# Forward DFT tables cut from six to four, the Q spectra from five matmul groups to four, with row 0 handled in the Q·conj(K) products on VectorE

A Trainium2 kernel in raw Bass, reviewed for correctness before it was run.

## The reference

~~~python
import numpy as np
import jax
import jax.numpy as jnp
def _softmax(x, axis=-1):
    return jax.nn.softmax(x, axis=axis)
def _gelu(x):
    return jax.nn.gelu(x, approximate=True)
def _silu(x):
    return jax.nn.silu(x)
def _sigmoid(x):
    return jax.nn.sigmoid(x)
def _layernorm(x, axis=-1, eps=1e-05):
    m = jnp.mean(x, axis=axis, keepdims=True)
    v = jnp.var(x, axis=axis, keepdims=True)
    return (x - m) / jnp.sqrt(v + eps)
def _scatter_add(tgt, idx, src, axis=0):
    return tgt.at[idx].add(src)
def _segment_sum(src, seg, n):
    return jax.ops.segment_sum(src, seg, n)
kernel_name = 'mk_flamingo_gated_d1_seqx_r2_bb7289'
def setup_inputs(seed: int=0):
    np.random.seed(seed)
    _w = jnp.asarray
    def _rec_inputs():
        import jax
        import jax.numpy as jnp
        _rk = jax.random.key(seed)
        x = -0.000125 + 0.9999 * jax.random.normal(jax.random.fold_in(_rk, 1), (8, 512, 2048), jnp.float32)
        _lenS = 512 - jax.random.randint(jax.random.fold_in(_rk, 7), (8,), 0, max(1, 512 // 4) + 1, jnp.int32)
        _lenS2 = 512 - jax.random.randint(jax.random.fold_in(_rk, 8), (8,), 0, max(1, 512 // 4) + 1, jnp.int32)
        _ctx_4096P = jax.random.normal(jax.random.fold_in(_rk, 11), (8, 16, 2048), jnp.float32)
        _ctx_4096c = jax.random.dirichlet(jax.random.fold_in(_rk, 511), 0.3 * jnp.ones((16,), jnp.float32), (8, 512))
        _ctx_4096t = jnp.einsum('bsk,bkd->bsd', _ctx_4096c, _ctx_4096P)
        _ctx_4096t = _ctx_4096t * jax.lax.rsqrt(jnp.mean(jnp.square(_ctx_4096t)) + 1e-12) * 0.953939
        ctx_4096 = -1.52775e-05 + 0.999936 * (_ctx_4096t + 0.3 * jax.random.normal(jax.random.fold_in(_rk, 611), (8, 512, 2048), jnp.float32))
        _g = jax.random.normal(jax.random.fold_in(_rk, 9001), (2, 1), jnp.float32)
        _g = jnp.sign(_g) * jnp.maximum(jnp.abs(_g), 1.0) + (_g == 0) * 1.0
        g_xattn = _g[0]
        g_ffn = _g[1]
        return (x, ctx_4096, g_xattn, g_ffn)
    x, ctx_4096, g_xattn, g_ffn = _rec_inputs()
    def _L0_xattn_setup():
        import jax, jax.numpy as jnp
        import numpy as np
        H = 8
        C = 2
        def _autocorrelation(Q, K, V):
            B, L, D = Q.shape
            d = D // H
            q = Q.reshape(B, L, H, d).transpose(0, 2, 1, 3)
            k = K.reshape(B, L, H, d).transpose(0, 2, 1, 3)
            v = V.reshape(B, L, H, d).transpose(0, 2, 1, 3)
            qf = jnp.fft.fft(q, axis=2)
            kf = jnp.fft.fft(k, axis=2)
            corr = jnp.fft.ifft(qf * jnp.conj(kf), axis=2).real
            topk = int(C * np.log(L))
            w, idx = jax.lax.top_k(corr.transpose(0, 1, 3, 2), topk)
            w = jax.nn.softmax(w, axis=-1)
            pos = jnp.arange(L)[:, None]
            out = jnp.zeros_like(v)
            for i in range(topk):
                g = jnp.minimum(idx[:, :, None, :, i] + pos, L - 1)
                out = out + w[:, :, None, :, i] * jnp.take_along_axis(v, g, axis=2)
            return out.transpose(0, 2, 1, 3).reshape(B, L, D)
        key = jax.random.key(seed)
        k1, k2, k3 = jax.random.split(key, 3)
        B, L, D = (16, 256, 2048)
        Q = jax.random.normal(k1, (B, L, D), dtype=jnp.float32)
        K = jax.random.normal(k2, (B, L, D), dtype=jnp.float32)
        V = jax.random.normal(k3, (B, L, D), dtype=jnp.float32)
        return {'Q': Q, 'K': K, 'V': V}
    _L0_xattn_all = _L0_xattn_setup()
    _L0_xattn_in = {k: v for k, v in _L0_xattn_all.items() if k in ()}
    del _L0_xattn_all
    def _L0_ffn_setup():
        import jax, jax.numpy as jnp
        import numpy as np
        B, S, D, O, E, R = (4, 1024, 2048, 2048, 8, 16)
        SCALING = 32.0 / 16.0
        MAX_THRESHOLD = 0.125
        key = jax.random.key(seed)
        ks = jax.random.split(key, 8)
        return {'x': jax.random.normal(ks[0], (B, S, D), jnp.float32), 'W_base': jax.random.normal(ks[1], (O, D), jnp.float32) * (1.0 / np.sqrt(D)), 'b_base': jax.random.normal(ks[2], (O,), jnp.float32) * 0.02, 'W_gate': jax.random.normal(ks[3], (E, D), jnp.float32) * (1.0 / np.sqrt(D)), 'W_thr': jax.random.normal(ks[4], (D,), jnp.float32) * (1.0 / np.sqrt(D)), 'b_thr': jax.random.normal(ks[5], (1,), jnp.float32) * 0.02, 'A_w': jax.random.normal(ks[6], (E, R, D), jnp.float32) * (1.0 / np.sqrt(D)), 'B_w': jax.random.normal(ks[7], (E, O, R), jnp.float32) * (1.0 / np.sqrt(R))}
    _L0_ffn_all = _L0_ffn_setup()
    _L0_ffn_in = {k: v for k, v in _L0_ffn_all.items() if k in ('W_base', 'b_base', 'W_gate', 'W_thr', 'b_thr', 'A_w', 'B_w')}
    del _L0_ffn_all
    return {'x': x, 'ctx_4096': ctx_4096, 'g_xattn': g_xattn, 'g_ffn': g_ffn, 'L0_ffn_W_base': _L0_ffn_in['W_base'], 'L0_ffn_b_base': _L0_ffn_in['b_base'], 'L0_ffn_W_gate': _L0_ffn_in['W_gate'], 'L0_ffn_W_thr': _L0_ffn_in['W_thr'], 'L0_ffn_b_thr': _L0_ffn_in['b_thr'], 'L0_ffn_A_w': _L0_ffn_in['A_w'], 'L0_ffn_B_w': _L0_ffn_in['B_w']}
def reference(x, ctx_4096, g_xattn, g_ffn, L0_ffn_W_base, L0_ffn_b_base, L0_ffn_W_gate, L0_ffn_W_thr, L0_ffn_b_thr, L0_ffn_A_w, L0_ffn_B_w):
    import jax
    import jax.numpy as jnp
    def _L0_xattn_ref(Q, K, V):
        import jax, jax.numpy as jnp
        import numpy as np
        H = 8
        C = 2
        def _autocorrelation(Q, K, V):
            B, L, D = Q.shape
            d = D // H
            q = Q.reshape(B, L, H, d).transpose(0, 2, 1, 3)
            k = K.reshape(B, L, H, d).transpose(0, 2, 1, 3)
            v = V.reshape(B, L, H, d).transpose(0, 2, 1, 3)
            qf = jnp.fft.fft(q, axis=2)
            kf = jnp.fft.fft(k, axis=2)
            corr = jnp.fft.ifft(qf * jnp.conj(kf), axis=2).real
            topk = int(C * np.log(L))
            w, idx = jax.lax.top_k(corr.transpose(0, 1, 3, 2), topk)
            w = jax.nn.softmax(w, axis=-1)
            pos = jnp.arange(L)[:, None]
            out = jnp.zeros_like(v)
            for i in range(topk):
                g = jnp.minimum(idx[:, :, None, :, i] + pos, L - 1)
                out = out + w[:, :, None, :, i] * jnp.take_along_axis(v, g, axis=2)
            return out.transpose(0, 2, 1, 3).reshape(B, L, D)
        return _autocorrelation(Q, K, V)
    def _L0_ffn_ref(x, W_base, b_base, W_gate, W_thr, b_thr, A_w, B_w):
        import jax, jax.numpy as jnp
        import numpy as np
        B, S, D, O, E, R = (4, 1024, 2048, 2048, 8, 16)
        SCALING = 32.0 / 16.0
        MAX_THRESHOLD = 0.125
        base = jnp.einsum('bsd,od->bso', x, W_base) + b_base
        xf = x.reshape(-1, D)
        gate = jax.nn.softmax(xf @ W_gate.T, axis=-1)
        thr = jax.nn.sigmoid(xf @ W_thr + b_thr[0]) * MAX_THRESHOLD
        adapted = gate - thr[:, None]
        selected = (adapted >= 0).astype(x.dtype)
        w = adapted * selected
        wsum = jnp.sum(w, axis=-1, keepdims=True)
        wsum = jnp.where(wsum == 0, jnp.ones_like(wsum), wsum)
        w = w / wsum
        h = jnp.einsum('nd,erd->ner', xf, A_w)
        moe = jnp.einsum('ner,ne,eor->no', h, w, B_w) * SCALING
        return base + moe.reshape(base.shape)
    x = x + jnp.tanh(g_xattn[0]) * _L0_xattn_ref(_layernorm(x, axis=-1), ctx_4096, ctx_4096)
    x = x + jnp.tanh(g_ffn[0]) * _L0_ffn_ref(_layernorm(x, axis=-1), L0_ffn_W_base, L0_ffn_b_base, L0_ffn_W_gate, L0_ffn_W_thr, L0_ffn_b_thr, L0_ffn_A_w, L0_ffn_B_w)
    return x
_drawn_inputs = setup_inputs
def setup_inputs(seed=0):
    import zlib
    import numpy as np
    out = dict(_drawn_inputs(seed))
    spreads = {}
    factors = {'L0_ffn_b_base': 5.933}
    for name, (base, spread) in spreads.items():
        noise = np.random.default_rng([zlib.crc32(name.encode()), seed]).standard_normal(out[name].shape)
        drawn = base * np.exp(spread * noise) if base else spread * noise
        out[name] = jnp.asarray(drawn.astype(out[name].dtype))
    for name, factor in factors.items():
        out[name] = (out[name] * factor).astype(out[name].dtype)
    return out
~~~

## The kernel before

This version passed the check below.

Parts that the change does not touch are left out, as marked.

~~~python
import concourse.bass as bass
from concourse import mybir
from contextlib import ExitStack
import numpy as np
B, L, D = 8, 512, 2048
C = 512
HALF = L // 2
TT = L // 128
NCH = D // C
STEPS = B * NCH
CT = C // 128
TOPK = int(2 * np.log(L))
EPS = 1e-5
ROWS = B * L // 128
E, R = 8, 16
KD = D // 128
NG = E * R + E + 1
SCALING = 2.0
MAX_THRESHOLD = 0.125
N_SCALE, W_SCALE = 16.0, 64.0
ER, EI, EIZ, ERZM, OR, OI = range(6)
FWD = 6 * 2 * 128
INV = 4 * HALF
T_SCALE = 16.0
P_SCALE = 1.0 / L
V_SCALE = P_SCALE / T_SCALE
def split16(a):
    hi = a.astype(np.float16)
    return np.stack([hi, (a - hi).astype(np.float16)], axis=1)
def dft_tables():
    t = np.arange(HALF)[:, None].astype(np.float64)
    g = np.arange(128)[None, :].astype(np.float64)
    even, odd = 2 * np.pi * g * t / HALF, 2 * np.pi * (2 * g + 1) * t / L
    nyquist = np.cos(np.pi * t[:, 0])
    er, eiz, o_r, oi = np.cos(even), -np.sin(even), np.cos(odd), -np.sin(odd)
    ei, erzm = eiz.copy(), er.copy()
    ei[:, 0], erzm[:, 0] = nyquist, -nyquist
    fwd = np.stack([er, ei, eiz, erzm, o_r, oi])
    fwd = fwd.reshape(6, 2, 128, 128).transpose(2, 0, 1, 3).reshape(128, FWD)
    ier, iei, ior, ioi = 2 * er.T / L, 2 * eiz.T / L, 2 * o_r.T / L, 2 * oi.T / L
    ier[0] /= 2
    iei[0] = nyquist / L
    inv = np.stack([ier, ior, iei, ioi], axis=1).reshape(128, INV)
    exact = np.concatenate([inv, np.eye(128)], axis=1).astype(np.float32)
    halves = np.concatenate([split16(fwd * T_SCALE).reshape(128, -1), split16(inv * (L * T_SCALE)).reshape(128, -1)], axis=1)
    return exact, halves
def newton(dve, step, done, sqrt_done, sqrt_n, var, std, tmp, mean, scale, bias, factor):
    ALU = mybir.AluOpType
    dve.wait_ge(sqrt_done, sqrt_n)
    dve.reciprocal(scale[:, :], std[:, :]).then_inc(step, 1)
    dve.wait_ge(step, done + 1)
    dve.tensor_tensor(tmp[:, :], scale[:, :], scale[:, :], ALU.mult).then_inc(step, 1)
    dve.wait_ge(step, done + 2)
    dve.tensor_tensor(tmp[:, :], tmp[:, :], var[:, :], ALU.mult).then_inc(step, 1)
    dve.wait_ge(step, done + 3)
    dve.tensor_scalar(tmp[:, :], tmp[:, :], -0.5 * factor, 1.5 * factor, ALU.mult, ALU.add).then_inc(step, 1)
    dve.wait_ge(step, done + 4)
    dve.tensor_tensor(scale[:, :], scale[:, :], tmp[:, :], ALU.mult).then_inc(step, 1)
    dve.wait_ge(step, done + 5)
    dve.scalar_tensor_tensor(out=bias[:, :], in0=mean, scalar=-1.0, in1=scale[:, :],
                             op0=ALU.mult, op1=ALU.mult).then_inc(step, 1)
def flamingo_kernel(nc, x, ctx_v, g_xattn, g_ffn, w_base, b_base, w_gate, w_thr, b_thr, a_w, b_w,
                    tables, tables16, out):
    f32, f16 = mybir.dt.float32, mybir.dt.float16
    ALU, ACT, AX = mybir.AluOpType, mybir.ActivationFunctionType, mybir.AxisListType
    ds = bass.ds
    x2 = nc.dram_tensor("x2_scratch", (B, L, D), f32, kind="Internal").ap()
# ... lines 68 to 74 left out
    with whole:
        def sem(name):
            return whole.enter_context(nc.semaphore(name))
        def keep(name, shape, dt=f32):
            return whole.enter_context(nc.sbuf_tensor(name, shape, dt))
# ... lines 80 to 83 left out
        bank = [whole.enter_context(nc.psum_tensor(f"bank{n}", [128, 512], f32)) for n in range(8)]
        b_loaded = sem("b_loaded")
        ident_loaded, gates_loaded, gates_ready = sem("ident_loaded"), sem("gates_loaded"), sem("gates_ready")
        with ExitStack() as s:
            def sb(name, shape, dt=f32):
                return s.enter_context(nc.sbuf_tensor(name, shape, dt))
            def both(t):
                return t[:, :].bitcast(f16).rearrange("p (h a c) -> p h a c", h=2, a=4)
            def four(t):
                return t[:, :].rearrange("p (a c) -> p a c", a=4)
            table = sb("table", [128, INV])
            table16 = sb("table16", [128, 2 * (FWD + INV)], f16)
            inv = table[:, :].rearrange("p (a q) -> p a q", a=4)
            fwd16 = table16[:, 0:2 * FWD].rearrange("p (h a j g) -> p h a j g", h=2, a=6, j=2)
            inv16 = table16[:, 2 * FWD:2 * (FWD + INV)].rearrange("p (h a q) -> p h a q", h=2, a=4)
            xt_mem = sb("xt", [128, TT * C])
            xt, q16 = four(xt_mem), both(xt_mem)
            qf = sb("qf", [128, TT, C])
            vt_mem = sb("vt", [128, TT * C])
            vt, k16 = four(vt_mem), both(vt_mem)
            v_last = sb("v_last", [128, C])
            kf = sb("kf", [128, TT, C])
            v16 = sb("v16", [128, 2, 2, C], f16)
            spec_v1 = sb("spec_v1", [128, 2, 4, C])
            spec_v = sb("spec_v", [128, 2, 4, C])
            prod_a = sb("prod_a", [128, 4, C])
            prod_b_mem = sb("prod_b", [128, 4 * C])
            prod_b, p16 = four(prod_b_mem), both(prod_b_mem)
            halves = sb("halves", [128, CT, C])
            corr = sb("corr", [128, CT, C])
            top = sb("top", [128, CT, 16])
            neg_max, w_sum, w_inv = sb("neg_max", [128, CT]), sb("w_sum", [128, CT]), sb("w_inv", [128, CT])
            w16 = sb("w16", [128, 2, TT, C], f16)
            spec_w = sb("spec_w", [128, 2, 5, C])
            spec_o = sb("spec_o", [128, 2, 4, C])
            term = sb("term", [128, 4, 2, C])
            eiz_scale = sb("eiz_scale", [128, 1])
            xres = sb("xres", [128, TT, C])
            xstat = sb("xstat", [128, TT, C])
            x_stats = sb("x_stats", [128, TT, NCH, 6])
            mv, var, std, tmp = sb("mv", [128, TT, 2]), sb("var", [128, TT]), sb("std", [128, TT]), sb("tmp", [128, TT])
            ln1_scale, ln1_bias = sb("ln1_scale", [128, TT]), sb("ln1_bias", [128, TT])
            v_dc = sb("v_dc", [1, C])
            dc_factor = sb("dc_factor", [1, 128])
            early = [prod_a[:, :, :], halves[:, :, :], corr[:, :, :], xres[:, :, :]]
            front, back = bank[0:3], bank[3:7]
            table16_loaded, table_loaded, dc_factor_set = sem("table16_loaded"), sem("table_loaded"), sem("dc_factor_set")
            x_loaded, v_loaded, v_last_loaded = sem("x_loaded"), sem("v_loaded"), sem("v_last_loaded")
            v_hi_made, v_lo_made, q_hi_made, q_lo_made = sem("v_hi_made"), sem("v_lo_made"), sem("q_hi_made"), sem("q_lo_made")
            p_hi_made, p_lo_made, w_lo_made = sem("p_hi_made"), sem("p_lo_made"), sem("w_lo_made")
            res_loaded, dc_loaded, x2_stored = sem("res_loaded"), sem("dc_loaded"), sem("x2_stored")
            early_loaded = [sem(f"early_loaded{n}") for n in range(NCH)]
            xstat_loaded, xstat_used = sem("xstat_loaded"), sem("xstat_used")
            ln1_var, ln1_sqrt, ln1_ready = sem("ln1_var"), sem("ln1_sqrt"), sem("ln1_ready")
            mv_made, ln1_step = sem("mv_made"), sem("ln1_step")
            x_normed, q_folded, v_shifted, k_folded = sem("x_normed"), sem("q_folded"), sem("v_shifted"), sem("k_folded")
            q_made, q_used, v_made, v_copied = sem("q_made"), sem("q_used"), sem("v_made"), sem("v_copied")
            prod_made, corr_made, halves_copied = sem("prod_made"), sem("corr_made"), sem("halves_copied")
            corr_ready, top_ready, exp_made, w_made, w_scaled = (sem("corr_ready"), sem("top_ready"), sem("exp_made"),
                                                                 sem("w_made"), sem("w_scaled"))
            w_turned, w_copied, wspec_made, wspec_copied = (sem("w_turned"), sem("w_copied"), sem("wspec_made"),
                                                            sem("wspec_copied"))
            term_made, term_added, dc_added, out_made, out_used = (sem("term_made"), sem("term_added"), sem("dc_added"),
                                                                   sem("out_made"), sem("out_used"))
            block = s.enter_context(nc.Block())
            LOOP, TURN = (2, STEPS - 6), NCH
            def least(i):
                return i if isinstance(i, int) else LOOP[0]
            def most(i):
                return i if isinstance(i, int) else LOOP[1] - 1
            def steps(eng, step):
                for i in range(LOOP[0]):
                    step(i, i % 2, i % NCH)
                with eng.Fori(0, (LOOP[1] - LOOP[0]) // TURN) as m:
                    for u in range(LOOP[0], LOOP[0] + TURN):
                        step(TURN * m + u, u % 2, u % NCH)
                for i in range(LOOP[1], STEPS + 1):
                    step(i, i % 2, i % NCH)
            OUT_ORDER = [2, 3, 0, 1]
            W_TABLES = [ER, EI, OR, OI]
            V_TABLES = [ER, OR, EI, OI]
            Q_TABLES = [ER, EIZ, ERZM, OR, OI]
            @block.sync
            def _(sp):
                def load_v(i):
                    if least(i) >= 1:
                        sp.wait_ge(v_made, 8 * i)
                    b, c = i // NCH, (i % NCH) * C
                    sp.nop(nofuse=True)
                    sp.dma_start(vt, v_t[b, :, :, ds(c, C)]).then_inc(v_loaded, 16)
                    sp.dma_start(v_last[:, :], ctx_v[b, L - 1:L, ds(c, C)].to_broadcast([128, C]))\
                      .then_inc(v_last_loaded, 16)
                def load_x(i):
                    if least(i) >= 1:
                        sp.wait_ge(q_made, 5 * i)
                    b, c = i // NCH, (i % NCH) * C
                    sp.nop(nofuse=True)
                    sp.dma_start(xt, x_t[b, :, :, ds(c, C)]).then_inc(x_loaded, 16)
                def load_res(i):
                    if least(i) >= 1:
                        sp.wait_ge(x2_stored, 16 * i)
                    b, c = i // NCH, (i % NCH) * C
                    sp.nop(nofuse=True)
                    sp.dma_start(xres[:, :, :], x_t[b, :, :, ds(c, C)]).then_inc(res_loaded, 16)
# ... lines 188 to 199 left out
                load_v(0)
                sp.dma_start(table16[:, :], tables16).then_inc(table16_loaded, 16)
                for n in range(NCH):
                    sp.dma_start(early[n], x_t[0, :, :, n * C:(n + 1) * C]).then_inc(early_loaded[n], 16)
# ... lines 204 to 227 left out
            def _(pe):
                def times3(to, weights, data, start, stop):
                    pe.matmul(to, weights[0], data[0], start=start, stop=False)
                    pe.matmul(to, weights[0], data[1], start=False, stop=False)
                    return pe.matmul(to, weights[1], data[0], start=False, stop=stop)
                def forward(to, tab, data):
                    for j in range(2):
                        mm = times3(to, [fwd16[:, h, tab, j, :] for h in range(2)], [data(h, j) for h in range(2)],
                                    j == 0, j == 1)
                    return mm
                def v_spectra(i):
                    for n in range(8):
                        if n < 4:
                            if least(i) >= 1:
                                pe.wait_ge(halves_copied, 4 * (i - 1) + n + 1)
                            if n == 0:
                                pe.wait_ge(v_lo_made, 3 * (i + 1))
                        else:
                            pe.wait_ge(v_copied, 8 * i + n - 3)
                        tab = V_TABLES[n % 4]
                        fold = 2 if tab >= OR else 0
                        forward(back[n % 4][:, :], tab,
                                (lambda h, j: k16[:, h, fold + j, :]) if n < 4 else (lambda h, j: v16[:, h, j, :]))\
                            .then_inc(v_made, 1)
                def q_spectra(i, first, last):
                    for n in range(first, last):
                        if n >= 3:
                            pe.wait_ge(q_used, 5 * i + n - 2)
                        elif least(i) >= 2:
                            pe.wait_ge(wspec_copied, 8 * (i - 1))
                        elif i == 1:
                            pe.wait_ge(q_used, 5)
                        if n == 0:
                            pe.wait_ge(q_lo_made, 2 * i + 1)
                        if n == 3:
                            pe.wait_ge(q_lo_made, 2 * i + 2)
                        tab = Q_TABLES[n]
                        fold = 2 if tab >= OR else 0
                        forward(front[n % 3][:, :], tab, lambda h, j: q16[:, h, fold + j, :]).then_inc(q_made, 1)
                def turn_w(c):
                    for j in range(TT):
                        if least(c) >= 1:
                            pe.wait_ge(out_used, 4 * (c - 1) + j + 1)
                        else:
                            pe.wait_ge(v_copied, 8 + 4 + j + 1)
                        for ct in range(CT):
                            if j == 0:
                                pe.wait_ge(w_scaled, 4 * c + ct + 1)
                            mm = pe.transpose(back[j][:, ct * 128:(ct + 1) * 128], corr[:, ct, j * 128:(j + 1) * 128],
                                              ident[:, :])
                        mm.then_inc(w_turned, 1)
                def w_spectra(c):
                    for k in range(8):
                        y, tab = k // 4, W_TABLES[k % 4]
                        if k >= 3:
                            pe.wait_ge(wspec_copied, 8 * c + k - 2)
                        elif most(c) + 1 < STEPS:
                            pe.wait_ge(q_used, 5 * (c + 1) + k + 3)
                        else:
                            pe.wait_ge(wspec_copied, 8 * c)
                        if k % 4 == 0:
                            pe.wait_ge(w_lo_made, 4 * c + 2 * y + 2)
                        forward(front[(5 + k) % 3][:, :], tab, lambda h, j: w16[:, h, 2 * y + j, :]).then_inc(wspec_made, 1)
                def correlate(i):
                    pe.wait_ge(p_lo_made, 2 * (i + 1))
                    for ct in range(CT):
                        if least(i) >= 1:
                            pe.wait_ge(w_lo_made, 4 * (i - 1) + ct + 1)
                        else:
                            pe.wait_ge(v_copied, 4 + ct + 1)
                        for o in range(2):
                            for k in range(2):
                                slot = o + 2 * k
                                mm = times3(back[ct][:, o * HALF:(o + 1) * HALF],
                                            [p16[:, h, slot, ct * 128:(ct + 1) * 128] for h in range(2)],
                                            [inv16[:, h, slot, :] for h in range(2)], k == 0, k == 1)
                        mm.then_inc(corr_made, 1)
                def out_tiles(c):
                    for j in range(TT):
                        if most(c) + 2 < STEPS:
                            pe.wait_ge(v_copied, 8 * (c + 2) + 4 + j + 1)
                        elif c + 2 == STEPS:
                            pe.wait_ge(halves_copied, 4 * (c + 1) + j + 1)
                        else:
                            pe.wait_ge(w_lo_made, 4 * c + j + 1)
                        if j == 0:
# ... lines 314 to 316 left out
                        h, p = OUT_ORDER[j] // 2, OUT_ORDER[j] % 2
                        for slot in range(4):
                            mm = pe.matmul(back[j][:, :], inv[:, slot, p * 128:(p + 1) * 128], spec_o[:, h, slot, :],
                                           start=(slot == 0), stop=(slot == 3))
                        mm.then_inc(out_made, 1)
                pe.wait_ge(table16_loaded, 16)
                v_spectra(0)
                pe.wait_ge(table_loaded, 16)
                pe.wait_ge(ident_loaded, 16)
                def step(i, par, phase):
                    if most(i) < STEPS:
                        q_spectra(i, 0, 3)
                    if least(i) >= 1:
                        turn_w(i - 1)
                    if most(i) < STEPS:
                        q_spectra(i, 3, 5)
                    if least(i) >= 1:
                        w_spectra(i - 1)
                    if most(i) < STEPS:
                        correlate(i)
                    if most(i) + 1 < STEPS:
                        v_spectra(i + 1)
                    if least(i) >= 1:
                        out_tiles(i - 1)
                steps(pe, step)
            @block.scalar
            def _(act):
# ... lines 344 to 349 left out
                def copy_v(i, par, first=0, last=8):
                    for n in range(first, last):
                        if n % 4 == 0 and least(i) >= 2:
                            act.wait_ge(term_made, 12 * (i - 2) + (4 if n == 0 else 12))
                        act.wait_ge(v_made, 8 * i + n + 1)
                        to = (spec_v if n < 4 else spec_v1)[:, par, n % 4, :]
                        act.activation(to, back[n % 4][:, :], ACT.Copy, scale=V_SCALE / T_SCALE).then_inc(v_copied, 1)
                def high_v(i):
                    act.wait_ge(v_shifted, 4 * i + 2)
# ... lines 359 to 366 left out
                def high_p(i):
                    act.wait_ge(prod_made, 2 * (i + 1))
                    for f in (0, 2):
                        act.activation(p16[:, 0, f:f + 2, :], prod_a[:, f:f + 2, :], ACT.Copy).then_inc(p_hi_made, 1)
                def copy_w(c):
                    if least(c) >= 1:
                        act.wait_ge(wspec_made, 8 * c)
                    for j in range(TT):
                        act.wait_ge(w_turned, 4 * c + j + 1)
                        act.activation(w16[:, 0, j, :], back[j][:, :], ACT.Copy).then_inc(w_copied, 1)
                def copy_wspec(c, first, last):
                    if first == 0 and least(c) >= 1:
                        act.wait_ge(term_made, 12 * c)
                    for k in range(first, last):
                        y, tab, view = k // 4, W_TABLES[k % 4], front[(5 + k) % 3]
                        act.wait_ge(wspec_made, 8 * c + k + 1)
                        if tab == EI:
                            act.wait_ge(wspec_copied, 8 * c + k)
                            act.activation(spec_w[0:1, y, 1, :], view[0:1, :], ACT.Copy, scale=1.0 / (V_SCALE * T_SCALE))
                            op = act.activation(spec_w[:, y, 3, :], view[:, :], ACT.Copy, scale=eiz_scale[:, :])
                        else:
                            for slot in {ER: (1, 0), OR: (2,), OI: (4,)}[tab]:
                                op = act.activation(spec_w[:, y, slot, :], view[:, :], ACT.Copy,
                                                    scale=1.0 / (V_SCALE * T_SCALE))
                        op.then_inc(wspec_copied, 1)
# ... lines 392 to 407 left out
                def deviation(b):
                    act.wait_ge(ln1_var, b + 1)
                    act.activation(std[:, :], var[:, :], ACT.Sqrt).then_inc(ln1_sqrt, 1)
                high_v(0)
                deviation(0)
                copy_v(0, 0, 0, 4)
                normalise(0)
                copy_v(0, 0, 4, 8)
                high_q(0)
                act.wait_ge(dc_factor_set, 3)
                act.wait_ge(gates_loaded, 32)
                act.activation(gates[:, :], gates_raw[:, :], ACT.Tanh).then_inc(gates_ready, 1)
                def step(i, par, phase):
                    if least(i) >= 1:
                        copy_w(i - 1)
                    if most(i) + 1 < STEPS:
                        high_v(i + 1)
                    if least(i) >= 1:
                        copy_wspec(i - 1, 0, 4)
# ... lines 427 to 430 left out
                    if most(i) + 1 < STEPS:
                        normalise(i + 1)
                    if phase == NCH - 2 and most(i) + NCH < STEPS:
                        deviation(i // NCH + 1)
                    if most(i) < STEPS:
# ... lines 436 to 440 left out
                    if most(i) < STEPS:
                        exponentials(i)
                    if least(i) >= 1 and most(i) + 1 < STEPS:
                        high_q(i + 1)
                    if most(i) < STEPS:
                        scale_w(i)
                steps(act, step)
            @block.vector
            def _(dve):
                def q_times_k(i, par, first, last):
                    if first == 0:
                        dve.wait_ge(v_copied, 8 * i + 4)
                        if least(i) >= 1:
                            dve.wait_ge(corr_made, 4 * i)
                    k = spec_v[:, par]
                    uses = [[(prod_a, 0, 0)], [(prod_b, 0, 2), (prod_a, 2, 0)], [(prod_b, 2, 2)],
                            [(prod_a, 1, 1), (prod_b, 3, 3)], [(prod_b, 1, 3), (prod_a, 3, 1)]]
                    for n in range(first, last):
                        dve.wait_ge(q_made, 5 * i + n + 1)
                        for to, slot, kslot in uses[n]:
                            op = dve.tensor_tensor(to[:, slot, :], front[n % 3][:, :], k[:, kslot, :], ALU.mult)
                        op.then_inc(q_used, 1)
                def low_w(c):
                    if least(c) >= 1:
                        dve.wait_ge(wspec_made, 8 * c)
                    for j in range(TT):
                        dve.wait_ge(w_copied, 4 * c + j + 1)
                        dve.tensor_tensor(w16[:, 1, j, :], back[j][:, :], w16[:, 0, j, :], ALU.subtract)\
                           .then_inc(w_lo_made, 1)
                def low_v(i):
# ... lines 471 to 485 left out
                def v_times_w(c, par, first, last):
# ... lines 487 to 500 left out
                    for n, (to, a, w) in list(enumerate(todo))[first:last]:
                        if n == 8:
                            dve.wait_ge(wspec_copied, 8 * c + 8)
                        if to is None:
# ... lines 505 to 507 left out
                            t += 1
                        dve.tensor_tensor(to, a, w, ALU.mult).then_inc(term_made, 1)
                def largest(i):
                    if least(i) >= 1:
# ... lines 512 to 523 left out
                    dve.wait_ge(corr_ready, base + 12)
                    dve.tensor_scalar(neg_max[:, :], top[:, :, 0], -1.0, None, ALU.mult).then_inc(top_ready, 1)
                    for ct in range(CT):
                        dve.match_replace(prod_a[:, ct, :], top[:, ct, 0:8], corr[:, ct, :], -3.0e38)\
                           .then_inc(corr_ready, 1)
                    for ct in range(CT):
                        dve.wait_ge(corr_ready, base + 12 + ct + 1)
                        dve.nop(nofuse=True)
                        dve.max(top[:, ct, 8:16], prod_a[:, ct, :]).then_inc(corr_ready, 1)
                def select(i):
                    for ct in range(CT):
# ... lines 535 to 541 left out
                def residual(c):
                    dve.wait_ge(res_loaded, 16 * (c + 1))
                    for j in range(TT):
                        t = OUT_ORDER[j]
                        dve.wait_ge(out_made, 4 * c + j + 1)
                        dve.scalar_tensor_tensor(out=xres[:, t, :], in0=back[j][:, :], scalar=gates[:, 0:1],
                                                 in1=xres[:, t, :], op0=ALU.mult, op1=ALU.add).then_inc(out_used, 1)
                def take_stats(n, chunk, early_from=None):
                    if early_from is not None:
                        dve.wait_ge(early_loaded[chunk], 16)
                    else:
                        dve.wait_ge(xstat_loaded, 16 * (n - NCH + 1))
                    x_from = xstat[:, :, :] if early_from is None else early_from
                    for t in range(TT):
                        op = dve.bn_stats(x_stats[:, t, chunk, :], x_from[:, t, :])
# ... lines 557 to 566 left out
                    newton(dve, ln1_step, 6 * b, ln1_sqrt, b + 1, var, std, tmp, mv[:, :, 0], ln1_scale, ln1_bias, 1.0)
                    dve.wait_ge(ln1_step, 6 * (b + 1))
                    dve.tensor_copy(tmp[:, :], ln1_bias[:, :]).then_inc(ln1_ready, 1)
                def step(i, par, phase):
                    if most(i) < STEPS:
                        q_times_k(i, par, 0, 3)
                    if least(i) >= 1:
                        low_w(i - 1)
                    if most(i) < STEPS:
                        q_times_k(i, par, 3, 5)
                    more = most(i) + NCH + 1 < STEPS
                    if most(i) + 1 < STEPS:
                        low_v(i + 1)
                    if more:
                        take_stats(i + NCH + 1, (phase + 1) % NCH)
                    if more and phase == NCH - 2:
                        variance(i // NCH + 1)
                    if least(i) >= 1:
                        v_times_w(i - 1, 1 - par, 0, 2)
# ... lines 586 to 591 left out
                    if most(i) < STEPS:
                        largest(i)
                        select(i)
                    if least(i) >= 1 and most(i) + 1 < STEPS:
                        low_q(i + 1)
                    if least(i) >= 1:
                        residual(i - 1)
                    if more and phase == NCH - 2:
                        dve.wait_ge(x_normed, 4 * (i + 2))
                        scales(i // NCH + 1)
                for n in range(NCH):
                    if n == 2:
                        low_v(0)
                    take_stats(n, n, early[n])
                variance(0)
                scales(0)
                low_q(0)
                dve.wait_ge(gates_ready, 1)
                take_stats(NCH, 0)
                steps(dve, step)
            @block.gpsimd
            def _(pool):
                def prepare_v(i):
                    pool.wait_ge(v_loaded, 16 * (i + 1))
                    pool.wait_ge(v_last_loaded, 16 * (i + 1))
                    if least(i) >= 1:
                        pool.wait_ge(v_lo_made, 3 * i)
                    for t in (2, 3, 0, 1):
# ... lines 620 to 622 left out
                    for j in range(4):
                        pool.tensor_tensor(kf[:, j, :], vt[:, j % 2, :], vt[:, 2 + j % 2, :],
                                           ALU.add if j < 2 else ALU.subtract).then_inc(k_folded, 1)
                def low_v1(i):
                    pool.wait_ge(v_hi_made, 3 * i + 1)
                    pool.tensor_tensor(v16[:, 1, :, :], vt[:, 2:4, :], v16[:, 0, :, :], ALU.subtract).then_inc(v_lo_made, 1)
                def fold_q(i):
                    if least(i) >= 1:
                        pool.wait_ge(q_lo_made, 2 * i)
                    pool.wait_ge(x_normed, 4 * (i + 1))
                    for j in range(4):
                        pool.tensor_tensor(qf[:, j, :], xt[:, j % 2, :], xt[:, 2 + j % 2, :],
                                           ALU.add if j < 2 else ALU.subtract).then_inc(q_folded, 1)
                def sum_qk(i):
                    pool.wait_ge(q_used, 5 * (i + 1))
                    pool.tensor_tensor(prod_a[:, 0:2, :], prod_a[:, 0:2, :], prod_b[:, 0:2, :], ALU.add)\
                        .then_inc(prod_made, 1)
                    pool.tensor_tensor(prod_a[:, 2:4, :], prod_a[:, 2:4, :], prod_b[:, 2:4, :], ALU.subtract)\
                        .then_inc(prod_made, 1)
                def sum_vw(c):
                    o1r, o1i, o0r, o0i = spec_o[:, 1, 0:2, :], spec_o[:, 1, 2:4, :], spec_o[:, 0, 0:2, :], spec_o[:, 0, 2:4, :]
                    todo = [(o0r, ALU.add, 2, 0), (o0i, ALU.subtract, 4, 0), (o1r, ALU.add, 6, 0),
                            (o1i, ALU.subtract, 8, 0), (o0r, ALU.add, 9, 1), (o0i, ALU.add, 10, 2),
                            (o0r, ALU.add, 11, 5), (o0i, ALU.subtract, 12, 6)]
                    pool.wait_ge(dc_loaded, 16 * (c + 1))
                    dc_row = v_dc[:, :].rearrange("p (a c) -> p a c", c=128)
                    pool.tensor_tensor(dc_row, dc_row, dc_factor[:, :].rearrange("p (a c) -> p a c", a=1).to_broadcast([1, CT, 128]),
                                       ALU.mult).then_inc(dc_added, 1)
                    dc_at = {3: 1, 7: 0}
                    for t, (to, sign, made, own) in enumerate(todo):
                        pool.wait_ge(term_made, 12 * c + made)
                        if own:
                            pool.wait_ge(term_added, 8 * c + own)
                        pool.tensor_tensor(to, to, term[:, t % 4], sign).then_inc(term_added, 1)
                        if t in dc_at:
                            if t == 3:
                                pool.wait_ge(dc_added, 3 * c + 1)
                            pool.wait_ge(term_added, 8 * c + t + 1)
                            dc = spec_o[0:1, dc_at[t], 0, :]
                            pool.tensor_tensor(dc, dc, v_dc[:, :], ALU.add).then_inc(dc_added, 1)
                pool.memset(dc_factor[:, :], float(L)).then_inc(dc_factor_set, 1)
                pool.memset(eiz_scale[:, :], 1.0 / (V_SCALE * T_SCALE)).then_inc(dc_factor_set, 1)
                pool.wait_ge(dc_factor_set, 2)
                pool.memset(eiz_scale[0:1, :], 0.0).then_inc(dc_factor_set, 1)
                prepare_v(0)
                low_v1(0)
                fold_q(0)
                def step(i, par, phase):
                    if most(i) + 1 < STEPS:
                        prepare_v(i + 1)
                        low_v1(i + 1)
                    if most(i) < STEPS:
# ... lines 675 to 680 left out
        with ExitStack() as s:
            def sb(name, shape, dt=f32):
                return s.enter_context(nc.sbuf_tensor(name, shape, dt))
# ... lines 684 to 704 left out
            NW = D // 128
            JOBS = NW + 3
            EARLY = 4
            DESCALE = 1.0 / (N_SCALE * W_SCALE)
# ... lines 709 to 734 left out
            FLOOP = (2, ROWS - 2)
# ... lines 736 to 747 left out
            with nc.Block() as block:
                @block.sync
                def _(sp):
# ... lines 751 to 753 left out
                    for m in range(JOBS - 1):
# ... lines 755 to 758 left out
                        if n <= NW:
                            sp.dma_start(to, w_base[m * 128:(m + 1) * 128, :]).then_inc(loaded, 16)
                        elif n == NW + 1:
                            sp.dma_start(to, a_w.rearrange("e r d -> (e r) d")).then_inc(loaded, 16)
                        else:
                            sp.dma_start(to[0:E, :], w_gate).then_inc(loaded, 16)
                            sp.dma_start(to[E:E + 1, :], w_thr.rearrange("(a n) -> a n", a=1)).then_inc(loaded, 16)
                        if m == 2:
                            x2_first()
# ... lines 768 to 787 left out
                def _(pe):
                    for n in range(JOBS):
                        if n == 0:
                            pe.wait_ge(b_loaded, 16 * E)
                        else:
                            m = n - 1
                            pe.wait_ge(row_loaded[m % 4], 16 * (m // 4 + 1) + (16 if n == JOBS - 1 else 0))
                        rows, source = (128 if n <= NW + 1 else E + 1), (weight_row(n) if n else norm)
                        for q in range(4):
# ... lines 797 to 915 left out
                def _(dve):
# ... lines 917 to 974 left out
                    def finish(i, par):
                        dve.wait_ge(bias_added, i + 1)
                        for o in range(4):
                            cols = slice(o * 512, (o + 1) * 512)
                            dve.wait_ge(dense_made, 4 * i + o + 1)
                            dve.scalar_tensor_tensor(out=row[:, par, cols], in0=dense[o][:, :], scalar=out_gate[:, :],
                                                     in1=row[:, par, cols], op0=ALU.mult, op1=ALU.add).then_inc(out_ready, 1)
                    def step(i, par):
                        gating(i)
# ... lines 984 to 997 left out
                    dve.wait_ge(small_loaded, 32)
                    dve.tensor_scalar(bias[:, :], bias[:, :], gates[:, 1:2], None, ALU.mult).then_inc(bias_ready, 1)
                    dve.tensor_scalar(out_gate[:, :], gates[:, 1:2], DESCALE, None, ALU.mult).then_inc(bias_ready, 1)
                    dve.tensor_scalar(thr_b[:, :], thr_b[:, :], -1.0, None, ALU.mult).then_inc(bias_ready, 1)
                    turned_lo(0, 0, 4)
                    tiles(dve, step)
# ... lines 1004 to 1012 left out
_INS = ['x', 'ctx_4096', 'g_xattn', 'g_ffn', 'L0_ffn_W_base', 'L0_ffn_b_base', 'L0_ffn_W_gate', 'L0_ffn_W_thr',
        'L0_ffn_b_thr', 'L0_ffn_A_w', 'L0_ffn_B_w']
def kernel(**inputs):
# ... lines 1016 to 1019 left out
    for name, a in [(n, inputs[n]) for n in _INS] + list(zip(("tables", "tables16"), dft_tables())):
        a = np.ascontiguousarray(a)
        arrays[f"in_{name}_dram"] = a
        args.append(nc.dram_tensor(f"in_{name}_dram", a.shape, mybir.dt.from_np(a.dtype), kind="ExternalInput").ap())
    out = nc.dram_tensor("out_0_dram", (B, L, D), mybir.dt.float32, kind="ExternalOutput").ap()
# ... lines 1025 to 1028 left out
~~~

## The change

The change drops the two special Q tables, EIZ and ERZM, so that Q, V and the weights all use the same ER, EI, OR and OI tables and each step runs one forward transform fewer on TensorE. Row 0 of EI carries the Nyquist term. A per-partition mask `not_row0` therefore zeroes row 0 in the two products that must not see it, and a one-partition product writes the Nyquist term into slot 2. The bank rotation, the semaphore counts and the table layout are renumbered from five Q groups to four.

~~~diff
--- before.py
+++ after.py
@@ -17,10 +17,10 @@
 NG = E * R + E + 1
 SCALING = 2.0
 MAX_THRESHOLD = 0.125
 N_SCALE, W_SCALE = 16.0, 64.0
-ER, EI, EIZ, ERZM, OR, OI = range(6)
-FWD = 6 * 2 * 128
+ER, EI, OR, OI = range(4)
+FWD = 4 * 2 * 128
 INV = 4 * HALF
 T_SCALE = 16.0
 P_SCALE = 1.0 / L
 V_SCALE = P_SCALE / T_SCALE
@@ -32,12 +32,12 @@
     g = np.arange(128)[None, :].astype(np.float64)
     even, odd = 2 * np.pi * g * t / HALF, 2 * np.pi * (2 * g + 1) * t / L
     nyquist = np.cos(np.pi * t[:, 0])
     er, eiz, o_r, oi = np.cos(even), -np.sin(even), np.cos(odd), -np.sin(odd)
-    ei, erzm = eiz.copy(), er.copy()
-    ei[:, 0], erzm[:, 0] = nyquist, -nyquist
-    fwd = np.stack([er, ei, eiz, erzm, o_r, oi])
-    fwd = fwd.reshape(6, 2, 128, 128).transpose(2, 0, 1, 3).reshape(128, FWD)
+    ei = eiz.copy()
+    ei[:, 0] = nyquist
+    fwd = np.stack([er, ei, o_r, oi])
+    fwd = fwd.reshape(4, 2, 128, 128).transpose(2, 0, 1, 3).reshape(128, FWD)
     ier, iei, ior, ioi = 2 * er.T / L, 2 * eiz.T / L, 2 * o_r.T / L, 2 * oi.T / L
     ier[0] /= 2
     iei[0] = nyquist / L
     inv = np.stack([ier, ior, iei, ioi], axis=1).reshape(128, INV)
@@ -93,9 +93,9 @@
                 return t[:, :].rearrange("p (a c) -> p a c", a=4)
             table = sb("table", [128, INV])
             table16 = sb("table16", [128, 2 * (FWD + INV)], f16)
             inv = table[:, :].rearrange("p (a q) -> p a q", a=4)
-            fwd16 = table16[:, 0:2 * FWD].rearrange("p (h a j g) -> p h a j g", h=2, a=6, j=2)
+            fwd16 = table16[:, 0:2 * FWD].rearrange("p (h a j g) -> p h a j g", h=2, a=4, j=2)
             inv16 = table16[:, 2 * FWD:2 * (FWD + INV)].rearrange("p (h a q) -> p h a q", h=2, a=4)
             xt_mem = sb("xt", [128, TT * C])
             xt, q16 = four(xt_mem), both(xt_mem)
             qf = sb("qf", [128, TT, C])
@@ -116,8 +116,9 @@
             w16 = sb("w16", [128, 2, TT, C], f16)
             spec_w = sb("spec_w", [128, 2, 5, C])
             spec_o = sb("spec_o", [128, 2, 4, C])
             term = sb("term", [128, 4, 2, C])
+            not_row0 = sb("not_row0", [128, 1])
             eiz_scale = sb("eiz_scale", [128, 1])
             xres = sb("xres", [128, TT, C])
             xstat = sb("xstat", [128, TT, C])
             x_stats = sb("x_stats", [128, TT, NCH, 6])
@@ -137,8 +138,9 @@
             ln1_var, ln1_sqrt, ln1_ready = sem("ln1_var"), sem("ln1_sqrt"), sem("ln1_ready")
             mv_made, ln1_step = sem("mv_made"), sem("ln1_step")
             x_normed, q_folded, v_shifted, k_folded = sem("x_normed"), sem("q_folded"), sem("v_shifted"), sem("k_folded")
             q_made, q_used, v_made, v_copied = sem("q_made"), sem("q_used"), sem("v_made"), sem("v_copied")
+            a2_made = sem("a2_made")
             prod_made, corr_made, halves_copied = sem("prod_made"), sem("corr_made"), sem("halves_copied")
             corr_ready, top_ready, exp_made, w_made, w_scaled = (sem("corr_ready"), sem("top_ready"), sem("exp_made"),
                                                                  sem("w_made"), sem("w_scaled"))
             w_turned, w_copied, wspec_made, wspec_copied = (sem("w_turned"), sem("w_copied"), sem("wspec_made"),
@@ -161,9 +163,9 @@
                     step(i, i % 2, i % NCH)
             OUT_ORDER = [2, 3, 0, 1]
             W_TABLES = [ER, EI, OR, OI]
             V_TABLES = [ER, OR, EI, OI]
-            Q_TABLES = [ER, EIZ, ERZM, OR, OI]
+            Q_TABLES = [ER, EI, OR, OI]
             @block.sync
             def _(sp):
                 def load_v(i):
                     if least(i) >= 1:
@@ -174,9 +176,9 @@
                     sp.dma_start(v_last[:, :], ctx_v[b, L - 1:L, ds(c, C)].to_broadcast([128, C]))\
                       .then_inc(v_last_loaded, 16)
                 def load_x(i):
                     if least(i) >= 1:
-                        sp.wait_ge(q_made, 5 * i)
+                        sp.wait_ge(q_made, 4 * i)
                     b, c = i // NCH, (i % NCH) * C
                     sp.nop(nofuse=True)
                     sp.dma_start(xt, x_t[b, :, :, ds(c, C)]).then_inc(x_loaded, 16)
                 def load_res(i):
@@ -251,16 +253,16 @@
                             .then_inc(v_made, 1)
                 def q_spectra(i, first, last):
                     for n in range(first, last):
                         if n >= 3:
-                            pe.wait_ge(q_used, 5 * i + n - 2)
+                            pe.wait_ge(q_used, 4 * i + n - 2)
                         elif least(i) >= 2:
                             pe.wait_ge(wspec_copied, 8 * (i - 1))
                         elif i == 1:
-                            pe.wait_ge(q_used, 5)
+                            pe.wait_ge(q_used, 4)
                         if n == 0:
                             pe.wait_ge(q_lo_made, 2 * i + 1)
-                        if n == 3:
+                        if n == 2:
                             pe.wait_ge(q_lo_made, 2 * i + 2)
                         tab = Q_TABLES[n]
                         fold = 2 if tab >= OR else 0
                         forward(front[n % 3][:, :], tab, lambda h, j: q16[:, h, fold + j, :]).then_inc(q_made, 1)
@@ -281,14 +283,14 @@
                         y, tab = k // 4, W_TABLES[k % 4]
                         if k >= 3:
                             pe.wait_ge(wspec_copied, 8 * c + k - 2)
                         elif most(c) + 1 < STEPS:
-                            pe.wait_ge(q_used, 5 * (c + 1) + k + 3)
+                            pe.wait_ge(q_used, 4 * (c + 1) + k + 2)
                         else:
                             pe.wait_ge(wspec_copied, 8 * c)
                         if k % 4 == 0:
                             pe.wait_ge(w_lo_made, 4 * c + 2 * y + 2)
-                        forward(front[(5 + k) % 3][:, :], tab, lambda h, j: w16[:, h, 2 * y + j, :]).then_inc(wspec_made, 1)
+                        forward(front[(4 + k) % 3][:, :], tab, lambda h, j: w16[:, h, 2 * y + j, :]).then_inc(wspec_made, 1)
                 def correlate(i):
                     pe.wait_ge(p_lo_made, 2 * (i + 1))
                     for ct in range(CT):
                         if least(i) >= 1:
@@ -328,9 +330,9 @@
                         q_spectra(i, 0, 3)
                     if least(i) >= 1:
                         turn_w(i - 1)
                     if most(i) < STEPS:
-                        q_spectra(i, 3, 5)
+                        q_spectra(i, 3, 4)
                     if least(i) >= 1:
                         w_spectra(i - 1)
                     if most(i) < STEPS:
                         correlate(i)
@@ -377,9 +379,9 @@
                 def copy_wspec(c, first, last):
                     if first == 0 and least(c) >= 1:
                         act.wait_ge(term_made, 12 * c)
                     for k in range(first, last):
-                        y, tab, view = k // 4, W_TABLES[k % 4], front[(5 + k) % 3]
+                        y, tab, view = k // 4, W_TABLES[k % 4], front[(4 + k) % 3]
                         act.wait_ge(wspec_made, 8 * c + k + 1)
                         if tab == EI:
                             act.wait_ge(wspec_copied, 8 * c + k)
                             act.activation(spec_w[0:1, y, 1, :], view[0:1, :], ACT.Copy, scale=1.0 / (V_SCALE * T_SCALE))
@@ -413,9 +415,9 @@
                 copy_v(0, 0, 0, 4)
                 normalise(0)
                 copy_v(0, 0, 4, 8)
                 high_q(0)
-                act.wait_ge(dc_factor_set, 3)
+                act.wait_ge(dc_factor_set, 5)
                 act.wait_ge(gates_loaded, 32)
                 act.activation(gates[:, :], gates_raw[:, :], ACT.Tanh).then_inc(gates_ready, 1)
                 def step(i, par, phase):
                     if least(i) >= 1:
@@ -452,14 +454,23 @@
                         dve.wait_ge(v_copied, 8 * i + 4)
                         if least(i) >= 1:
                             dve.wait_ge(corr_made, 4 * i)
                     k = spec_v[:, par]
-                    uses = [[(prod_a, 0, 0)], [(prod_b, 0, 2), (prod_a, 2, 0)], [(prod_b, 2, 2)],
+                    uses = [[(prod_a, 0, 0), (prod_b, 2, 2)], [(prod_a, 2, 0), (prod_b, 0, 2)],
                             [(prod_a, 1, 1), (prod_b, 3, 3)], [(prod_b, 1, 3), (prod_a, 3, 1)]]
                     for n in range(first, last):
-                        dve.wait_ge(q_made, 5 * i + n + 1)
+                        dve.wait_ge(q_made, 4 * i + n + 1)
                         for to, slot, kslot in uses[n]:
-                            op = dve.tensor_tensor(to[:, slot, :], front[n % 3][:, :], k[:, kslot, :], ALU.mult)
+                            if kslot == 2:
+                                op = dve.scalar_tensor_tensor(out=to[:, slot, :], in0=front[n % 3][:, :], scalar=not_row0[:, :],
+                                                              in1=k[:, kslot, :], op0=ALU.mult, op1=ALU.mult)
+                            else:
+                                op = dve.tensor_tensor(to[:, slot, :], front[n % 3][:, :], k[:, kslot, :], ALU.mult)
+                            if n == 1 and kslot == 0:
+                                op.then_inc(a2_made, 1)
+                        if n == 1:
+                            dve.wait_ge(a2_made, i + 1)
+                            op = dve.tensor_tensor(prod_a[0:1, 2, :], front[n % 3][0:1, :], k[0:1, 2, :], ALU.mult)
                         op.then_inc(q_used, 1)
                 def low_w(c):
                     if least(c) >= 1:
                         dve.wait_ge(wspec_made, 8 * c)
@@ -572,9 +583,9 @@
                         q_times_k(i, par, 0, 3)
                     if least(i) >= 1:
                         low_w(i - 1)
                     if most(i) < STEPS:
-                        q_times_k(i, par, 3, 5)
+                        q_times_k(i, par, 3, 4)
                     more = most(i) + NCH + 1 < STEPS
                     if most(i) + 1 < STEPS:
                         low_v(i + 1)
                     if more:
@@ -606,8 +617,9 @@
                 variance(0)
                 scales(0)
                 low_q(0)
                 dve.wait_ge(gates_ready, 1)
+                dve.wait_ge(dc_factor_set, 5)
                 take_stats(NCH, 0)
                 steps(dve, step)
             @block.gpsimd
             def _(pool):
@@ -633,9 +645,9 @@
                     for j in range(4):
                         pool.tensor_tensor(qf[:, j, :], xt[:, j % 2, :], xt[:, 2 + j % 2, :],
                                            ALU.add if j < 2 else ALU.subtract).then_inc(q_folded, 1)
                 def sum_qk(i):
-                    pool.wait_ge(q_used, 5 * (i + 1))
+                    pool.wait_ge(q_used, 4 * (i + 1))
                     pool.tensor_tensor(prod_a[:, 0:2, :], prod_a[:, 0:2, :], prod_b[:, 0:2, :], ALU.add)\
                         .then_inc(prod_made, 1)
                     pool.tensor_tensor(prod_a[:, 2:4, :], prod_a[:, 2:4, :], prod_b[:, 2:4, :], ALU.subtract)\
                         .then_inc(prod_made, 1)
@@ -661,9 +673,11 @@
                             dc = spec_o[0:1, dc_at[t], 0, :]
                             pool.tensor_tensor(dc, dc, v_dc[:, :], ALU.add).then_inc(dc_added, 1)
                 pool.memset(dc_factor[:, :], float(L)).then_inc(dc_factor_set, 1)
                 pool.memset(eiz_scale[:, :], 1.0 / (V_SCALE * T_SCALE)).then_inc(dc_factor_set, 1)
-                pool.wait_ge(dc_factor_set, 2)
+                pool.memset(not_row0[:, :], 1.0).then_inc(dc_factor_set, 1)
+                pool.wait_ge(dc_factor_set, 3)
+                pool.memset(not_row0[0:1, :], 0.0).then_inc(dc_factor_set, 1)
                 pool.memset(eiz_scale[0:1, :], 0.0).then_inc(dc_factor_set, 1)
                 prepare_v(0)
                 low_v1(0)
                 fold_q(0)
~~~

## The check

The check is the build for the chip, then a run in the instruction-level simulator with its race detector on. The run must end, and the outputs must be finite and agree with the reference within bounds. The ways it can end:

A. it passes
B. a data race: two accesses to the same memory (SBUF, PSUM or DRAM) that nothing orders, a PSUM bank conflict among them
C. a semaphore race: a wait that different increments can meet, or an increment or clear that is not ordered with a wait and can change what the wait sees
D. deadlock or hang: instructions wait on each other for ever, whether the build finds the cycle, the simulator stops, or the run times out
E. NaN or inf turns up in an output or on the way
F. wrong values: finite, but they differ from the reference by more than the check allows
G. a read of memory that was never written or still holds another tile's data, or an access out of bounds
H. the build refuses the kernel: no space, an operand or instruction that the hardware rules do not allow, or a check of the builder such as low-precision accumulation
I. the chip stops the program with an error

## The review, before the run

**Algebra, row by row.** For rows other than 0, `prod_a[0] + prod_b[0]` is ER·KER + EI·KEI, and `prod_a[2] - prod_b[2]` is EI·KER − ER·KEI. These are the real and imaginary parts of Q·conj(K).
- Row 0, slot 0: DC·DC plus (Nyquist·0)·K, which is DC·DC.
- Row 0, slot 2: first Nyquist·DC, then overwritten by `front[n % 3][0:1, :]` times `k[0:1, 2, :]`, which is Nyquist·Nyquist. Subtracting `prod_b[2]` row 0, now 0, leaves it alone. The old version reached the same value as 0 − (−Nyquist)·K.
- `kslot == 2` occurs only in the ER and EI groups, so the odd products are untouched.

**Tables.** `np.stack([er, ei, o_r, oi])` matches `ER, EI, OR, OI = range(4)`. The reshape to (4, 2, 128, 128), FWD = 1024 and `a=4` in `fwd16` agree. The DRAM width is 2·(FWD+INV), the same as `table16`. `tab >= OR` still selects the odd fold.

**Row-0 overwrite (least trusted place).** Two VectorE writes hit `prod_a[0:1, 2, :]`. The first carries `a2_made`, and the second follows `dve.wait_ge(a2_made, i + 1)`. There is one increment per step, so the count is exact on every trip. `q_used` moves to the overwrite, the last reader of `front[1]`. The earlier op on `prod_b[0]` has no increment of its own, but the old two-op groups also put the increment on the last op only.

**Front banks.** Q uses banks 0, 1, 2, 0. The weights use `front[(4 + k) % 3]`, that is 1, 2, 0, 1, 2, 0, 1, 2, and PE and `copy_wspec` both changed.
- k=0 reuses bank 1 and needs `q_used` 4(c+1)+2. k=1 reuses bank 2 and needs +3. k=2 reuses bank 0 and needs +4. The wait `4 * (c + 1) + k + 2` gives these.
- Q group 3 reuses bank 0 after `4 * i + 1`, which follows both ER products.
- For k ≥ 3, `8 * c + k - 2` still names the copy three groups back.
- Step 1 waits for `q_used` 4. The last weight step waits for `wspec_copied` 8·31.

**q16 readiness.** OR is now group 2, and its wait for `q_lo_made` 2i+2 moved with it, ahead of `turn_w`. `low_q(i)` sits on VectorE before `q_times_k(i)`, so this earlier wait depends on nothing later on PE.

**Deadlock.** `low_w(i-1)` lies between Q groups 2 and 3 on VectorE, and `turn_w` lies between them on PE. Only k=2 of the weight spectra needs Q group 3. That group needs `low_w`, which needs only `w_copied` and the previous step's `wspec_made`. No cycle.

**prod_b and p16 reuse.** `prod_b[2]` is now written in group 0. The guard `corr_made, 4 * i` stands before group 0, so the previous correlation has finished reading `p16`.

**xt reuse.** `load_x` waits for `q_made` 4·i, all four groups of the earlier step. `sum_qk` waits for 4·(i+1).

**Mask setup.** Three full memsets, a wait for 3, then the two row-0 memsets make five increments. ScalarE and VectorE both wait for 5 before the steps. GpSimd alone increments this semaphore.

**Operands and space.** `scalar_tensor_tensor` has one PSUM input, one SBUF input and an fp32 `[128, 1]` scalar, the form `residual` already uses. All start at partition 0. The Trainium skill's page "PSUM — Partial Sum Buffer" allows one PSUM tensor input per VectorE instruction, and that holds here. `table16` shrinks by 2 KiB per partition, far more than `not_row0` adds. One semaphore more is harmless.

**Numerics.** Multiplying by 1.0 is exact and row 0 is finite, so top-k sees essentially the old correlation values.

The remaining doubt is an old count of five in a part not shown. The known users of `q_made` and `q_used` all changed.

A 92%, B 2%, C 1%, D 2%, E 0.5%, F 1.5%, G 0.3%, H 0.5%, I 0.2%.

Forecast: A

## The result

The version passed the check.

## Which parts matter

Each of these was run through the same check:

- the change without its part at lines 178 to 262 (from `sp.wait_ge(q_made, 5 * i)`) of the kernel before: failed with a data race ("RaceCondition: Single-core race (core 0) / READ(xt) without proper synchronization with prior op WRITE(xt) which is Activation instruction #18, but this READ is only synchronized with Activation instructions through #17. / Prior Instruction I-3629 : ACT Activation out=[dt.float16@xt_set+1024:[[4096, 128], [1, 1024]]] in=[dt.float32@qf_set+1024:[[2048, 128], [1, 1024]], 0, 1, 0] func=ActivationFunctionType.Copy  update:S[q_hi_made]++1")
- the change without its part at lines 381 to 461 (from `y, tab, view = k // 4, W_TABLES[k % 4], front[(5 + k) % 3]`) of the kernel before: read memory that it had not written, or went out of bounds ("RuntimeError: Attempt to read data for sbuf tensor prod_b (id: 21) accessed memory that's partially uninitialized")
- the change without its part at lines 576 to 665 (from `q_times_k(i, par, 3, 5)`) of the kernel before: was refused by the build ("IndexError: list index out of range /   line 622, in _: steps(dve, step) /   line 158, in steps: step(i, i % 2, i % NCH)")

## Why

The five old Q groups used the ER, EIZ, ERZM, OR and OI tables, with row 0 already prepared in EIZ and ERZM. The new version shares one EI table, so row 0 is corrected on VectorE and every count of five becomes four. The full version passed, so the pieces agree together. The three runs with parts left out show how some of them hold.

**Readiness of q16.** The odd folds of Q are read first by the OR group. OR has moved from group 3 to group 2 of `Q_TABLES = [ER, EI, OR, OI]`, and `if n == 2:` moves the wait on `q_lo_made, 2 * i + 2` with it. One run put back the part that holds this line, and the race detector reported a READ of `xt` ordered with Activation only "through #17", against a write by "#18". That write covers float16 elements 1024 to 2047 per partition, which is `q16` hi, folds 2 and 3. With the wait at `n == 3`, group 2 reads those folds after only `2 * i + 1`.

The same run also restored `load_x`'s wait of `5 * i` and PE's `q_used, 5`. The run stopped in step 0, before either could show an effect. Counted by hand, step 0 gives four `q_made`, and the fifth would come from PE's group 0 of step 1, which itself needs the x that `load_x(1)` brings. That would be a hang (not run).

**All four slots written.** `sum_qk` reads `prod_b[:, 0:2, :]` and `prod_b[:, 2:4, :]`. Each of slots 0 to 3 must be written in groups 0 to 3. With the old `uses` list put back, group 3 writes only `(prod_a, 1, 1), (prod_b, 3, 3)`, and the fifth entry, which fills `prod_b` slot 1, never runs. The simulator then stopped on `prod_b` "partially uninitialized". The new list puts `(prod_b, 1, 3), (prod_a, 3, 1)` in entry 3.

**Loop bounds.** With `q_times_k(i, par, 3, 5)` put back, the build stopped with "list index out of range", since `uses` and the range must agree.

**Row 0.** `not_row0` removes row 0 from the two `kslot == 2` products. Slot 0 then keeps DC·DC. Slot 2 is overwritten by Nyquist·Nyquist, and the subtraction takes away zero. Without the mask, slot 0 would be DC·DC plus Nyquist·Nyquist (not run). The overwrite of `prod_a[0:1, 2, :]` follows the full-width write through `dve.wait_ge(a2_made, i + 1)`, with one increment per step. Dropping that wait would leave two writes to the same bytes with no semaphore between them (not run). `q_used` for group 1 is now raised by the overwrite, which is the last reader of `front[1]`.

**Front banks.** Q uses banks 0, 1, 2, 0, so the weights start at bank 1, and PE and ScalarE both use `front[(4 + k) % 3]`. The wait `4 * (c + 1) + k + 2` names group 1, 2 and 3 as the last reader of banks 1, 2 and 0. A stale `+ 3` would ask at k=2 for `4 * (c + 1) + 5`, one more than that step gives (not run).

**What is not settled.** The parts left out are bundles, and each run stopped at the first fault it met. No run isolates the row-0 overwrite, the mask, VectorE's `dc_factor_set, 5` wait, the weight-bank waits or the table layout. They rest on the full pass and on the counts above.

## On a chip

Nothing shown ran on a chip. The Trainium skill's page "VectorE: DVE Perf Modes" says that the pipeline drain does not make a same-engine read-after-write safe; the pair of writes to row 0 of `prod_a` slot 2 is a write after a write, which that statement does not name, and the code puts an explicit wait on `a2_made` between them. Any time saved by dropping the fifth group is also not shown.

## The review in hindsight

The forecast of A was right. A step that a run bears out was pairing each moved group with its wait: "OR is now group 2, and its wait for `q_lo_made` 2i+2 moved with it". The run with that part left out raced on exactly that region of `xt`. The bank table with `4 * (c + 1) + k + 2` and the count of increments per step were also worked with numbers.

One thing was thin. The review checked that the products come out right in each row, but did not spell out that the four entries of `uses` together write all four slots of `prod_b`. The run with the old list shows that this is a property `sum_qk` depends on. The line `uses = [[(prod_a, 0, 0), (prod_b, 2, 2)], ...` was there to count. The review named the row-0 overwrite as least trusted, and no run tests that place by itself.

## What to carry to other kernels

When a group is removed from a fixed sequence, follow the data each remaining group reads and move its readiness wait with it, because a wait left at the old index can come after the first group that needs it. Check that the table of outputs still writes every slot the consumer reads, since an entry that the shorter loop no longer reaches can leave a slot unwritten. Check too that loop ranges and list lengths were shortened together.
